# A change to a kernel

A Trainium2 kernel in Tile for eight cores. Each change is traced through the code before it is run; then its result is given, and at the end why.

## The inputs

From the reference program:

~~~python
kernel_name = 'mk_sandwich_d1_jaxref_r8_b0f2b5'
~~~

The reference program's inputs, by name, type and shape, before any split over the cores:

~~~text
L0_attn_x: bfloat16 [8, 256, 256]
L0_attn_Wq: bfloat16 [256, 256]
L0_attn_Wk: bfloat16 [256, 64]
L0_attn_Wv: bfloat16 [256, 64]
L0_attn_Wo: bfloat16 [256, 256]
L0_attn_b_out: bfloat16 [256]
L0_ffn_w_router: bfloat16 [8, 256]
L0_ffn_wg: bfloat16 [8, 640, 256]
L0_ffn_wu: bfloat16 [8, 640, 256]
L0_ffn_wd: bfloat16 [8, 256, 640]
L0_ffn_sg: bfloat16 [2, 640, 256]
L0_ffn_su: bfloat16 [2, 640, 256]
L0_ffn_sd: bfloat16 [2, 256, 640]
~~~

## The kernel

This version passes the check below.

~~~python
import numpy as np
import concourse.bass as bass
from concourse import mybir
F32 = mybir.dt.float32
BF = mybir.dt.bfloat16
H16 = mybir.dt.float16
ACT = mybir.ActivationFunctionType
ALU = mybir.AluOpType
AX = mybir.AxisListType
T, D, NH, NG, HD = 256, 256, 32, 8, 8
E, I = 8, 640
PMAX = 60000.0
FALLBACK = True
SCALE = 1.0 / np.sqrt(8.0)
NEG = -1.0e30
def input_shard_spec():
    return {"L0_attn_x": (("core_a", "core_b", "hbm"), None, None)}
def _consts():
    h = np.zeros((128, 1664), np.float32)
    h[:, 0:128] = np.eye(128)
    inv = 1.0 / 10000.0 ** (np.arange(0, HD, 2, dtype=np.float32) / HD)
    fr = np.outer(np.arange(T, dtype=np.float32), inv)
    p = np.arange(128)
    h[:, 128:128 + T] = np.cos(fr).T[p % 4]
    h[:, 128 + T:128 + 2 * T] = np.sin(fr).T[p % 4] * np.where(p % 8 < 4, -1.0, 1.0)[:, None]
    for k in range(4):
        h[:, 640 + 128 * k:768 + 128 * k] = ((p % 32) // 8 == k)[:, None]
        h[:, 1152 + 128 * k:1280 + 128 * k] = (p // 32 == k)[:, None]
    sel = np.zeros((128, 4, 128), np.float32)
    for j in range(4):
        for g in range(4):
            for d in range(8):
                sel[32 * g + 8 * j + d, j, 32 * g + d] = 1.0
    f = np.zeros((128, 142), np.float32)
    f[:, 0:128] = np.eye(128)
    for k in range(4):
        f[:, 128 + k] = (p % 32) // 8 == k
    f[:, 132] = p % 32 != 8
    f[:, 133] = -1.0 * (p % 32 == 8)
    for k in range(4):
        f[:, 134 + k] = p // 32 == k
    for tb in range(2):
        f[:, 138 + tb] = 1.0 / ((p + 128 * tb) * 2.0 ** -7 + 2.0 ** -14)
    b = np.zeros((128, 256), np.float32)
    b[:, 0:128] = np.where(p[None, :] > p[:, None], NEG, 0.0)
    b[:, 128:] = np.eye(128)
    return h, sel.reshape(128, 512), f, b
def kernel(tc, ins, outs):
    nc = tc.nc
    x_d = ins["L0_attn_x"]
    h_np, sel_np, f_np, b_np = _consts()
    import ml_dtypes
    ch_d = nc.inline_tensor(h_np.astype(np.float16), name="ch16")
    cs_d = nc.inline_tensor(sel_np.astype(np.float16), name="csel")
    cf_d = nc.inline_tensor(f_np, name="cf32")
    cb_d = nc.inline_tensor(b_np.astype(ml_dtypes.bfloat16), name="cbf")
    SYNC = mybir.DependencyInfo(mybir.DependencyClass.Sync, mybir.DependencyReason.DATA)
    with tc.sbuf_pool(name="w", bufs=1) as wp, tc.sbuf_pool(name="wk", bufs=3) as wk, \
            tc.psum_pool(name="ps", bufs=3) as ps:
        BUFS = {"s2": 3, "ms": 1, "pv": 1}
        def P(shape, dt, tag):
            return ps.tile(shape, dt, tag=tag, name=tag, bufs=BUFS[tag])
        def S2():
            return P([128, 2, 512], F32, "s2")
        MANUAL = {mybir.EngineType.PE, mybir.EngineType.Activation, mybir.EngineType.DVE, mybir.EngineType.Pool}
        msched = tc.manual_schedule(engines=MANUAL)
        msched.__enter__()
        res = wp.tile([128, 2, D + 2], BF, name="res")
        wz = wp.tile([128, 512], H16, name="wz")
        nc.vector.memset(wz[:], 0.0)
        wbank = P([128, 512], F32, "pv")
        def warm(n):
            for _ in range(n):
                nc.tensor.matmul(wbank[:], lhsT=wz[:, 0:128], rhs=wz[:], start=True, stop=True, skip_group_check=True)
        x_sb = wp.tile([128, 2, D], BF, name="x_sb")
        wq = wp.tile([128, 2, 256], BF, name="wq")
        wkk = wp.tile([128, 2, 64], BF, name="wkk")
        wv = wp.tile([128, 2, 64], BF, name="wv")
        ch = wp.tile([128, 640], H16, name="ch")
        cm = wp.tile([128, 2, 4, 128], H16, name="cm")
        cf = wp.tile([128, f_np.shape[1]], F32, name="cf")
        cb = wp.tile([128, 256], BF, name="cb")
        cs = wp.tile([128, 4, 128], H16, name="cs")
        wo = wp.tile([128, 2, 256], BF, name="wo")
        bo = wp.tile([1, 256], BF, name="bo")
        wr = wp.tile([8, 256], BF, name="wr")
        nc.sync.dma_start(out=x_sb[:, 0, :], in_=x_d[0, 0:128])
        nc.scalar.dma_start(out=wkk[:], in_=ins["L0_attn_Wk"].rearrange("(k p) c -> p k c", p=128))
        nc.sync.dma_start(out=wq[:], in_=ins["L0_attn_Wq"].rearrange("(k p) c -> p k c", p=128))
        nc.scalar.dma_start(out=ch[:], in_=ch_d[:, 0:640])
        nc.sync.dma_start(out=x_sb[:, 1, :], in_=x_d[0, 128:256])
        nc.scalar.dma_start(out=cm[:].rearrange("p a j t -> p (a j t)"), in_=ch_d[:, 640:1664])
        nc.sync.dma_start(out=wv[:], in_=ins["L0_attn_Wv"].rearrange("(k p) c -> p k c", p=128))
        def late_loads():
            nc.gpsimd.dma_start(out=wo[:], in_=ins["L0_attn_Wo"].rearrange("(k p) c -> p k c", p=128))
            nc.gpsimd.dma_start(out=bo[:], in_=ins["L0_attn_b_out"].rearrange("(o c) -> o c", o=1))
            nc.gpsimd.dma_start(out=cf[:], in_=cf_d[:, :])
            nc.gpsimd.dma_start(out=cb[:], in_=cb_d[:, :])
            nc.gpsimd.dma_start(out=wr[:], in_=ins["L0_ffn_w_router"][:, :])
            nc.gpsimd.dma_start(out=cs[:].rearrange("p j m -> p (j m)"), in_=cs_d[:, :])
        identh = ch[:, 0:128]
        cosT = ch[:, 128:128 + T]
        sinT = ch[:, 128 + T:128 + 2 * T]
        ident32 = cf[:, 0:128]
        lo = cf[:, 138:140]
        maskb = cb[:, 0:128]
        identb = cb[:, 128:256]
        nc.scalar.preload_act_table(ACT.Exp)
        nhalf = wp.tile([128, 2], F32, name="nhalf")
        nc.gpsimd.memset(nhalf[:], -0.5)
        econ = wp.tile([128, 8], F32, name="econ")
        nc.gpsimd.memset(econ[:], float(np.exp(1.0)))
        va = wp.tile([128, 2, NG, 9], H16, name="va")
        nc.gpsimd.memset(va[:, :, :, 8:9], 1.0)
        ones = wp.tile([1, 128], BF, name="ones")
        nc.gpsimd.memset(ones[:], 1.0)
        onec = wp.tile([128, 1], BF, name="onec")
        nc.gpsimd.memset(res[:, 0, D:D + 2], 0.0)
        nc.gpsimd.memset(onec[:], 1.0)
        rank = wp.tile([128, 8], F32, name="rank")
        for e in range(8):
            nc.gpsimd.memset(rank[:, e:e + 1], float(8 - e))
        warm(9)
        tri = wp.tile([128, 512], H16, name="tri")
        nc.gpsimd.memset(tri[:], 1.0)
        nc.gpsimd.affine_select(out=tri[:], in_=tri[:], pattern=[[0, 4], [1, 128]], compare_op=ALU.is_ge,
                                fill=0.0, base=0, channel_multiplier=-1)
        def ln_stats(src, name):
            mv = wk.tile([128, 2], F32, name=name + "mv")
            ve = wk.tile([128, 1], F32, name=name + "ve")
            rs = wk.tile([128, 1], F32, name=name + "rs")
            st = wk.tile([128, 6], F32, name=name + "st")
            first = nc.vector.bn_stats(out=st[:], in_=src)
            nc.vector.bn_aggr(out=mv[:], in_=st[:])
            nc.vector.tensor_scalar_add(out=ve[:], in0=mv[:, 1:2], scalar1=1e-5)
            nc.gpsimd.tensor_tensor(out=rs[:], in0=ve[:], in1=nhalf[:, 0:1], op=ALU.pow)
            return mv, rs, first
        wqk = wp.tile([128, 2, 2, 2, 256], BF, name="wqk")
        xnT = wp.tile([128, 2, T], H16, name="xnT")
        v1 = wq[:].rearrange("p k (h d) -> p k h d", d=8)
        kv = wkk[:].rearrange("p k (g d) -> p k g d", d=8)
        v2 = wqk[:, :, 1, 0, :].rearrange("p k (h d) -> p k h d", d=8)
        def ln1_apply(b, mv, rs):
            xn = wk.tile([128, D], H16, name="xn")
            nc.vector.tensor_scalar(out=xn[:], in0=x_sb[:, b, :], scalar1=mv[:, 0:1], scalar2=rs[:],
                                    op0=ALU.subtract, op1=ALU.mult)
            return xn
        def ln1_transpose(b, xn):
            tp = P([128, 2, 128], H16, "ms")
            for k in range(2):
                nc.tensor.transpose(tp[:, k, :], xn[:, 128 * k:128 * k + 128], identh)
            nc.scalar.copy(out=xnT[:, :, 128 * b:128 * b + 128], in_=tp[:])
        mv0, rs0, gate = ln_stats(x_sb[:, 0, :], "l1")
        for k in range(2):
            wka = wqk[:, k, 0, 1, :].rearrange("p (g j d) -> p g j d", g=8, j=4)
            wkr = wqk[:, k, 1, 1, :].rearrange("p (g j d) -> p g j d", g=8, j=4)
            nc.vector.tensor_copy(out=wka, in_=kv[:, k].unsqueeze(2).broadcast_to([128, 8, 4, 8]))
            nc.gpsimd.tensor_copy(out=wkr[:, :, :, 0:4], in_=kv[:, k, :, 4:8].unsqueeze(2).broadcast_to([128, 8, 4, 4]))
            nc.gpsimd.tensor_copy(out=wkr[:, :, :, 4:8], in_=kv[:, k, :, 0:4].unsqueeze(2).broadcast_to([128, 8, 4, 4]))
        nc.scalar.copy(out=v2[:, :, :, 0:4], in_=v1[:, :, :, 4:8])
        nc.scalar.copy(out=v2[:, :, :, 4:8], in_=v1[:, :, :, 0:4])
        xn0 = ln1_apply(0, mv0, rs0)
        ln1_transpose(0, xn0)
        warm(2)
        mv1, rs1, _ = ln_stats(x_sb[:, 1, :], "l1")
        xn1 = ln1_apply(1, mv1, rs1)
        late_loads()
        def tload(shape, name, src):
            t_ = wp.tile(shape, BF, name=name)
            i_ = nc.sync.dma_start_transpose(out=t_[:], in_=src)
            tc.add_manual_dep(i_.ins, gate.ins.name, SYNC, reason="weights after the first loads")
            return t_
        ffw = []
        for nm, e2 in [("s", 0)] + [("w", e) for e in range(4)]:
            g = tload([128, 2, 2 * I], f"{nm}g{e2}", ins[f"L0_ffn_{nm}g"][2 * e2:2 * e2 + 2].rearrange("e i h -> (e i) h"))
            u = tload([128, 2, 2 * I], f"{nm}u{e2}", ins[f"L0_ffn_{nm}u"][2 * e2:2 * e2 + 2].rearrange("e i h -> (e i) h"))
            d = tload([128, 5, 2 * D], f"{nm}d{e2}", ins[f"L0_ffn_{nm}d"][2 * e2:2 * e2 + 2].rearrange("e h i -> (e h) i"))
            ffw += [(g, u, d, 0), (g, u, d, 1)]
        qk = wp.tile([128, 2, 2, T], H16, name="qk")
        qbd = wp.tile([128, 2, 4, T], H16, name="qbd")
        kg = wp.tile([128, 2, 4, T], H16, name="kg")
        def project_pe(b):
            tsl = slice(128 * b, 128 * b + 128)
            pr = S2()
            prv = pr[:].rearrange("p a (q c t) -> p a q c t", q=2, c=2)
            for ar in (1, 0):
                for q in range(2):
                    for c in range(2):
                        for k in range(2):
                            w_ = wq[:, k, 128 * c:128 * c + 128] if (ar, q) == (0, 0) else wqk[:, k, ar, q, 128 * c:128 * c + 128]
                            nc.tensor.matmul(prv[:, ar, q, c, :], lhsT=w_, rhs=xnT[:, k, tsl], start=(k == 0), stop=(k == 1))
            return pr
        def rotary(b, pr):
            tsl = slice(128 * b, 128 * b + 128)
            r16 = wk.tile([128, 4, 128], H16, name="r16")
            nc.scalar.copy(out=r16[:], in_=pr[:, 1, :].rearrange("p (a t) -> p a t", a=4))
            t1 = wk.tile([128, 4, 128], H16, name="t1")
            nc.vector.tensor_tensor(out=t1[:], in0=pr[:, 0, :].rearrange("p (a t) -> p a t", a=4),
                                    in1=cosT[:, tsl].unsqueeze(1).broadcast_to([128, 4, 128]), op=ALU.mult)
            t2 = wk.tile([128, 4, 128], H16, name="t2")
            nc.vector.tensor_tensor(out=t2[:], in0=r16[:], in1=sinT[:, tsl].unsqueeze(1).broadcast_to([128, 4, 128]), op=ALU.mult)
            nc.vector.tensor_tensor(out=qk[:, :, :, tsl].rearrange("p q c t -> p (q c) t"), in0=t1[:], in1=t2[:], op=ALU.add)
            for hf in range(2):
                nc.vector.tensor_tensor(out=kg[:, hf, :, tsl], in0=qk[:, 1, hf, tsl].unsqueeze(1).broadcast_to([128, 4, 128]),
                                        in1=cm[:, 1], op=ALU.mult)
                nc.vector.tensor_tensor(out=qbd[:, hf, :, tsl], in0=qk[:, 0, hf, tsl].unsqueeze(1).broadcast_to([128, 4, 128]),
                                        in1=cm[:, 0], op=ALU.mult)
        def project_v(b):
            tsl = slice(128 * b, 128 * b + 128)
            v = P([128, 64], F32, "ms")
            for k in range(2):
                nc.tensor.matmul(v[:], lhsT=xnT[:, k, tsl], rhs=wv[:, k, :], start=(k == 0), stop=(k == 1))
            nc.scalar.copy(out=va[:, b, :, 0:8], in_=v[:].rearrange("p (g d) -> p g d", d=8))
        pr0 = project_pe(0)
        rotary(0, pr0)
        ln1_transpose(1, xn1)
        pr1 = project_pe(1)
        rotary(1, pr1)
        project_v(0)
        project_v(1)
        ctxT = wp.tile([128, 2, T], H16, name="ctxT")
        x1 = wp.tile([128, 2, D], F32, name="x1")
        xfT = wp.tile([128, 2, T], F32, name="xfT")
        xbT = wp.tile([128, 2, T], BF, name="xbT")
        every = wp.tile([128, 2, 8, D + 2], BF, name="every")
        okt = wp.tile([128, 2, NH], BF, name="okt")
        comb = wp.tile([128, 2, 8], F32, name="comb")
        wrT = wp.tile([128, 2, 8], F32, name="wrT")
        acc = wp.tile([128, 2, D], F32, name="acc")
        jobs = [[(0, u // 4, u % 4, 0), (0, (u + 1) // 4, (u + 1) % 4, 0)] for u in range(0, 8, 2)]
        jobs += [[(1, u // 4, u % 4, 0), (1, u // 4, u % 4, 1)] for u in range(8)]
        pts, pvt = {}, {}
        def S(i):
            st = S2()
            for z, (tb, hf, gg, sb) in enumerate(jobs[i]):
                nc.tensor.matmul(st[:, z, :], lhsT=kg[:, hf, gg, 128 * sb:128 * sb + 128],
                                 rhs=qbd[:, hf, :, 128 * tb:128 * tb + 128], start=True, stop=True, skip_group_check=True)
            pt = wk.tile([128, 2, 512], H16, name="pt", bufs=6)
            nc.scalar.activation(out=pt[:], in_=st[:], func=ACT.Exp, scale=float(SCALE))
            z0 = 0 if tb == 0 else 1
            sel = pt[:, z0:2, :].rearrange("p z (j t) -> p (z j) t", j=4)
            if i in (1, 2, 3):
                sel = pt[:, 1, :].rearrange("p (j t) -> p j t", j=4)
                nc.vector.tensor_tensor(out=pt[:, 0, :], in0=pt[:, 0, :], in1=tri[:], op=ALU.mult)
                z0 = 1
            nc.gpsimd.affine_select(out=sel, in_=sel, pattern=[[0, 4 * (2 - z0)], [1, 128]], compare_op=ALU.is_ge,
                                    fill=0.0, base=0, channel_multiplier=-1)
            pts[i] = pt
        def V(i):
            pt = pts[i]
            for z, (tb, hf, gg, sb) in enumerate(jobs[i]):
                if sb != tb:
                    continue
                if tb not in pvt:
                    pvt[tb] = P([128, NH, 9], F32, "pv")
                for j in range(4):
                    for s2 in range(tb + 1):
                        nc.tensor.matmul(pvt[tb][:, 16 * hf + 4 * gg + j, :], lhsT=pt[:, s2 if tb else z, 128 * j:128 * j + 128],
                                         rhs=va[:, s2, 4 * hf + gg, :], start=(s2 == 0), stop=(s2 == tb))
        def check(tb, rc):
            hi = wk.tile([128, NH], F32, name="hi")
            nc.vector.tensor_scalar(out=hi[:], in0=rc[:], scalar1=1.0 / PMAX, scalar2=None, op0=ALU.is_ge)
            nc.vector.scalar_tensor_tensor(out=okt[:, tb, :], in0=rc[:], scalar=lo[:, tb:tb + 1], in1=hi[:],
                                           op0=ALU.is_le, op1=ALU.mult)
        def post(tb, pv):
            tsl = slice(128 * tb, 128 * tb + 128)
            rc = wk.tile([128, NH], F32, name="rc")
            nc.vector.reciprocal(out=rc[:], in_=pv[:, :, 8])
            ctx = wk.tile([128, NH, 8], H16, name="ctx")
            nc.vector.tensor_tensor(out=ctx[:], in0=pv[:, :, 0:8], in1=rc[:].unsqueeze(2).broadcast_to([128, NH, 8]), op=ALU.mult)
            yield
            cp = P([128, 2, 128], H16, "ms")
            for k in range(2):
                nc.tensor.transpose(cp[:, k, :], ctx[:].rearrange("p h d -> p (h d)")[:, 128 * k:128 * k + 128], identh)
            nc.vector.tensor_copy(out=ctxT[:, :, tsl], in_=cp[:])
            yield
            ao = P([128, D], F32, "ms")
            nc.tensor.matmul(ao[:], lhsT=ones[:], rhs=bo[:], start=True, stop=False)
            for k in range(2):
                nc.tensor.matmul(ao[:], lhsT=ctxT[:, k, tsl], rhs=wo[:, k, :], start=False, stop=(k == 1))
            mv, rs, _ = ln_stats(ao[:], "l2")
            yield
            an = wk.tile([128, D], F32, name="an")
            nc.vector.tensor_scalar(out=an[:], in0=ao[:], scalar1=mv[:, 0:1], scalar2=rs[:], op0=ALU.subtract, op1=ALU.mult)
            nc.vector.tensor_tensor(out=x1[:, tb, :], in0=an[:], in1=x_sb[:, tb, :], op=ALU.add)
            mv, rs, _ = ln_stats(x1[:, tb, :], "l3")
            yield
            xnf = wk.tile([128, D], F32, name="xnf")
            nc.vector.tensor_scalar(out=xnf[:], in0=x1[:, tb, :], scalar1=mv[:, 0:1], scalar2=rs[:],
                                    op0=ALU.subtract, op1=ALU.mult)
            yield
            xp = P([128, 2, 128], F32, "ms")
            for k in range(2):
                nc.tensor.transpose(xp[:, k, :], xnf[:, 128 * k:128 * k + 128], ident32)
            nc.vector.tensor_copy(out=xbT[:, :, tsl], in_=xp[:])
            nc.vector.tensor_copy(out=xfT[:, :, tsl], in_=xp[:])
            yield
            lg = P([128, 8], F32, "ms")
            for k in range(2):
                nc.tensor.matmul(lg[:], lhsT=xfT[:, k, tsl], rhs=wrT[:, k, :], start=(k == 0), stop=(k == 1))
            nl = wk.tile([128, 8], F32, name="nl")
            nc.vector.tensor_scalar_mul(out=nl[:], in0=lg[:], scalar1=-1.0)
            sc = wk.tile([128, 8], F32, name="sc")
            nc.gpsimd.tensor_tensor(out=sc[:], in0=econ[:], in1=nl[:], op=ALU.pow)
            yield
            nc.vector.tensor_scalar_add(out=sc[:], in0=sc[:], scalar1=1.0)
            nc.vector.reciprocal(out=sc[:], in_=sc[:])
            cur = sc
            sels = []
            for r in range(2):
                mx = wk.tile([128, 1], F32, name="mx")
                nc.vector.reduce_max(out=mx[:], in_=cur[:], axis=AX.X)
                eq = wk.tile([128, 8], F32, name="eq")
                nc.vector.scalar_tensor_tensor(out=eq[:], in0=cur[:], scalar=mx[:], in1=rank[:], op0=ALU.is_equal, op1=ALU.mult)
                k1 = wk.tile([128, 1], F32, name="k1")
                nc.vector.reduce_max(out=k1[:], in_=eq[:], axis=AX.X)
                oh = wk.tile([128, 8], F32, name="oh")
                nc.vector.tensor_scalar(out=oh[:], in0=eq[:], scalar1=k1[:], scalar2=None, op0=ALU.is_equal)
                sels.append((mx, oh))
                if r == 0:
                    cur = wk.tile([128, 8], F32, name="cur2")
                    nc.vector.scalar_tensor_tensor(out=cur[:], in0=oh[:], scalar=-4.0, in1=sc[:], op0=ALU.mult, op1=ALU.add)
                yield
            tot = wk.tile([128, 1], F32, name="tot")
            nc.vector.tensor_tensor(out=tot[:], in0=sels[0][0][:], in1=sels[1][0][:], op=ALU.add)
            nc.vector.reciprocal(out=tot[:], in_=tot[:])
            sel = wk.tile([128, 8], F32, name="sel")
            nc.vector.tensor_tensor(out=sel[:], in0=sels[0][1][:], in1=sels[1][1][:], op=ALU.add)
            nc.vector.scalar_tensor_tensor(out=comb[:, tb, :], in0=sel[:], scalar=tot[:], in1=sc[:], op0=ALU.mult, op1=ALU.mult)
            yield
            check(tb, rc)
        def step(g, n=1):
            for _ in range(n):
                next(g, None)
        ORDER = [(0, 0), (1, 0), (2, 0), (0, 1), (1, 1), (2, 1), (3, 0), (4, 0), (3, 1), (4, 1)]
        def ffn(order):
            act = {}
            chunks = [(tb, 2 * p + q, c) for p, tb in order for q in range(2) for c in range(5)]
            pend = []
            seen = []
            def down(tb, n):
                if n == 0:
                    return
                ns = (0, 1) if n == 1 else (n,)
                y = P([128, D], F32, "ms" if len(seen) > 11 and len(seen) % 2 else "pv")
                seen.append(n)
                for m in ns:
                    _, _, dT, q = ffw[m]
                    for c in range(5):
                        nc.tensor.matmul(y[:], lhsT=act[tb, m, c], rhs=dT[:, c, D * q:D * q + D],
                                         start=(m == ns[0] and c == 0), stop=(m == n and c == 4))
                if n == 1:
                    nc.vector.tensor_copy(out=acc[:, tb, :], in_=y[:])
                else:
                    nc.vector.scalar_tensor_tensor(out=acc[:, tb, :], in0=y[:], scalar=comb[:, tb, n - 2:n - 1],
                                                   in1=acc[:, tb, :], op0=ALU.mult, op1=ALU.add)
                if n == 9:
                    final[0](tb)
            for i in range(0, len(chunks), 4):
                gu = S2()
                grp = chunks[i:i + 4]
                for z, (tb, n, c) in enumerate(grp):
                    gT, uT, _, q = ffw[n]
                    for a, w in ((0, gT), (1, uT)):
                        for k in range(2):
                            nc.tensor.matmul(gu[:, a, 128 * z:128 * z + 128], lhsT=w[:, k, I * q + 128 * c:I * q + 128 * c + 128],
                                             rhs=xbT[:, k, 128 * tb:128 * tb + 128], start=(k == 0), stop=(k == 1))
                m = 128 * len(grp)
                s_ = wk.tile([128, 512], BF, name="silu")
                nc.scalar.activation(out=s_[:, 0:m], in_=gu[:, 0, 0:m], func=ACT.Silu)
                a_ = wk.tile([128, 512], BF, name="act", bufs=10)
                nc.vector.tensor_tensor(out=a_[:, 0:m], in0=s_[:, 0:m], in1=gu[:, 1, 0:m], op=ALU.mult)
                for z, key in enumerate(grp):
                    act[key] = a_[:, 128 * z:128 * z + 128]
                if pend:
                    down(*pend.pop(0))
                for tb, n, c in grp:
                    if c == 4:
                        pend.append((tb, n))
                yield
            for key in pend:
                down(*key)
        final = [None]
        def exchange(every, res, f):
            with tc.collective(replica_groups=[list(range(8))], shared_outs=[every[:]], sems=2) as cc:
                def fin(tb):
                    mv, rs, _ = ln_stats(acc[:, tb, :], "l4")
                    fn = wk.tile([128, D], F32, name="fn")
                    nc.vector.tensor_scalar(out=fn[:], in0=acc[:, tb, :], scalar1=mv[:, 0:1], scalar2=rs[:],
                                            op0=ALU.subtract, op1=ALU.mult)
                    nc.vector.tensor_tensor(out=res[:, tb, 0:D], in0=fn[:], in1=x1[:, tb, :], op=ALU.add)
                    cc.remote_dma_broadcast_einops(every[:, tb], res[:, tb, :], remote_sem=cc.sems[tb], repeat="R p f -> S p R f")
                    cc.wait_inc(cc.sems[tb], 16, acquire=[every[:, tb]])
                    nc.sync.dma_start(out=outs[0].rearrange("r (b p) d -> b p r d", p=128)[tb], in_=every[:, tb, :, 0:D])
                final[0] = fin
                for _ in f:
                    pass
        for i in range(4):
            S(i)
        wrp = P([128, 2, 8], BF, "ms")
        for k in range(2):
            nc.tensor.transpose(wrp[:, k, :], wr[:, 128 * k:128 * k + 128], identb[0:8, 0:8])
        nc.vector.tensor_copy(out=wrT[:], in_=wrp[:])
        S(4)
        V(0)
        S(5)
        V(1)
        S(6)
        V(2)
        S(7)
        V(3)
        p0 = post(0, pvt[0])
        step(p0)
        S(8)
        step(p0)
        V(4)
        S(9)
        step(p0)
        V(5)
        S(10)
        V(6)
        step(p0)
        S(11)
        V(7)
        step(p0)
        V(8)
        V(9)
        idle = S2()
        for _ in range(3):
            nc.tensor.matmul(idle[:, 0, :], lhsT=wz[:, 0:128], rhs=wz[:], start=True, stop=True, skip_group_check=True)
        V(10)
        step(p0)
        V(11)
        p1 = post(1, pvt[1])
        f = ffn(ORDER)
        for n0, n1 in [(0, 1), (1, 1), (0, 1), (1, 1), (2, 1), (1, 1), (0, 1), (0, 1), (0, 1), (0, 1), (0, 1), (0, 1), (0, 1)]:
            step(p1, n1)
            step(p0, n0)
            step(f)
        okf = wp.tile([128, 1], F32, name="okf")
        nc.vector.reduce_sum(out=okf[:], in_=okt[:].rearrange("p a b -> p (a b)"), axis=AX.X)
        nc.vector.tensor_scalar(out=res[:, 1, D:D + 2], in0=okf[:].broadcast_to([128, 2]), scalar1=float(2 * NH), scalar2=None,
                                op0=ALU.not_equal)
        exchange(every, res, f)
        msched.__exit__(None, None, None)
        anyb = wp.tile([128, 1], BF, name="anyb")
        nc.vector.reduce_max(out=anyb[:], in_=every[:, 1, :, D], axis=AX.X)
        okp = P([1, 1], F32, "ms")
        nc.tensor.matmul(okp[:], lhsT=anyb[:], rhs=onec[:], start=True, stop=True)
        bad = wp.tile([1, 1], mybir.dt.int32, name="bad")
        nc.vector.tensor_copy(out=bad[:], in_=okp[:])
        def safe_attention(tb, kaug, pv):
            tsl = slice(128 * tb, 128 * tb + 128)
            nj = 4 if tb == 0 else 2
            for hf in range(2):
                mt = wp.tile([128, 4, 128], BF, name=f"m{tb}{hf}")
                nc.gpsimd.memset(mt[:], 0.0)
                for gg in range(4):
                    rows = slice(32 * gg, 32 * gg + 32)
                    for j0 in range(0, 4, nj):
                        s_ = S2()[:, 0, :].rearrange("p (j s) -> p j s", j=nj)
                        nc.tensor.matmul(s_[:, :, 128 * tb:128 * tb + 128], lhsT=identb,
                                         rhs=maskb.unsqueeze(1).broadcast_to([128, nj, 128]),
                                         start=True, stop=True, skip_group_check=True)
                        for jj in range(nj):
                            nc.tensor.matmul(s_[:, jj, :], lhsT=qbd[rows, hf, j0 + jj, tsl], rhs=qk[rows, 1, hf, 0:512 // nj],
                                             start=False, stop=True, skip_group_check=True)
                        nc.vector.reduce_max(out=mt[:, j0:j0 + nj, 32 * gg + 8], in_=s_, axis=AX.X)
                rp = P([128, 4, 128], F32, "ms")
                for j in range(4):
                    nc.tensor.matmul(rp[:, j, :], lhsT=cs[:, j, :], rhs=qk[:, 0, hf, tsl], start=True, stop=False)
                    nc.tensor.matmul(rp[:, j, :], lhsT=mt[:, j, :], rhs=identb, start=False, stop=True)
                qa = wk.tile([128, 4, 128], H16, name="qa")
                nc.scalar.copy(out=qa[:], in_=rp[:])
                for gg in range(4):
                    rows = slice(32 * gg, 32 * gg + 32)
                    pts = []
                    for sb in range(tb + 1):
                        st = S2()
                        nc.tensor.matmul(st[:, 0, :], lhsT=kaug[rows, hf, 128 * sb:128 * sb + 128], rhs=qa[rows],
                                         start=True, stop=True)
                        pt = wk.tile([128, 4, 128], H16, name="spt", bufs=6)
                        nc.scalar.activation(out=pt[:], in_=st[:, 0, :].rearrange("p (j t) -> p j t", j=4), func=ACT.Exp, scale=float(SCALE))
                        if sb == tb:
                            nc.gpsimd.affine_select(out=pt[:], in_=pt[:], pattern=[[0, 4], [1, 128]], compare_op=ALU.is_ge,
                                                    fill=0.0, base=0, channel_multiplier=-1)
                        pts.append(pt)
                    for j in range(4):
                        h = 16 * hf + 4 * gg + j
                        for sb in range(tb + 1):
                            nc.tensor.matmul(pv[:, h, :], lhsT=pts[sb][:, j, :], rhs=va[:, sb, 4 * hf + gg, :],
                                             start=(sb == 0), stop=(sb == tb))
        if FALLBACK:
            unsafe = nc.values_load(bad[0:1, 0:1], min_val=0, max_val=128)
            with tc.If(unsafe > 0, preferred_fallthrough_block=False, name="unsafe"):
                kaug = wp.tile([128, 2, T], H16, name="kaug")
                nc.vector.tensor_scalar(out=kaug[:], in0=qk[:, 1], scalar1=cf[:, 132:133], scalar2=cf[:, 133:134],
                                        op0=ALU.mult, op1=ALU.add)
                for tb in range(2):
                    pv = P([128, NH, 9], F32, "pv")
                    safe_attention(tb, kaug, pv)
                    for _ in post(tb, pv):
                        pass
                res2 = wp.tile([128, 2, D + 2], BF, name="res2")
                nc.vector.memset(res2[:, :, D:D + 2], 0.0)
                every2 = wp.tile([128, 2, 8, D + 2], BF, name="every2")
                exchange(every2, res2, ffn(ORDER))
~~~

## The check

Each version is built for the chip and then run in the instruction-level simulator with its race detector on. The run must end, and the outputs must be finite and agree with the reference within bounds. A version can fail by a data race, a semaphore race, a deadlock, NaN or inf, wrong values, a read of memory that it has not written, or a refusal by the build. The simulator fills memory that was never written with NaN and refuses most reads of bytes that still belong to an earlier tile. Tile gives a tile its slot at its first write; tiles of one tag take their slots in the order in which the code first writes them, while other ready work may be reordered; a deadlock over slots is found when the kernel is built.

## Change 1, to the kernel above

~~~diff
--- before.py
+++ after.py
@@ -289,17 +289,18 @@
             nc.vector.tensor_scalar(out=xnf[:], in0=x1[:, tb, :], scalar1=mv[:, 0:1], scalar2=rs[:],
                                     op0=ALU.subtract, op1=ALU.mult)
             yield
-            xp = P([128, 2, 128], F32, "ms")
+            xl = P([128, 512], F32, "ms")
+            xp = xl[:, 0:256].rearrange("p (k t) -> p k t", k=2)
             for k in range(2):
                 nc.tensor.transpose(xp[:, k, :], xnf[:, 128 * k:128 * k + 128], ident32)
-            nc.vector.tensor_copy(out=xbT[:, :, tsl], in_=xp[:])
-            nc.vector.tensor_copy(out=xfT[:, :, tsl], in_=xp[:])
-            yield
-            lg = P([128, 8], F32, "ms")
+            nc.vector.tensor_copy(out=xbT[:, :, tsl], in_=xp)
+            nc.vector.tensor_copy(out=xfT[:, :, tsl], in_=xp)
+            yield
+            lg = xl[:, 256:264]
             for k in range(2):
-                nc.tensor.matmul(lg[:], lhsT=xfT[:, k, tsl], rhs=wrT[:, k, :], start=(k == 0), stop=(k == 1))
+                nc.tensor.matmul(lg, lhsT=xfT[:, k, tsl], rhs=wrT[:, k, :], start=(k == 0), stop=(k == 1))
             nl = wk.tile([128, 8], F32, name="nl")
-            nc.vector.tensor_scalar_mul(out=nl[:], in0=lg[:], scalar1=-1.0)
+            nc.vector.tensor_scalar_mul(out=nl[:], in0=lg, scalar1=-1.0)
             sc = wk.tile([128, 8], F32, name="sc")
             nc.gpsimd.tensor_tensor(out=sc[:], in0=econ[:], in1=nl[:], op=ALU.pow)
             yield
@@ -356,6 +357,12 @@
                                                    in1=acc[:, tb, :], op0=ALU.mult, op1=ALU.add)
                 if n == 9:
                     final[0](tb)
+            def gate_up(grp, s_, gu, m):
+                a_ = wk.tile([128, 512], BF, name="act", bufs=10)
+                nc.vector.tensor_tensor(out=a_[:, 0:m], in0=s_[:, 0:m], in1=gu[:, 1, 0:m], op=ALU.mult)
+                for z, key in enumerate(grp):
+                    act[key] = a_[:, 128 * z:128 * z + 128]
+            prev = None
             for i in range(0, len(chunks), 4):
                 gu = S2()
                 grp = chunks[i:i + 4]
@@ -368,16 +375,20 @@
                 m = 128 * len(grp)
                 s_ = wk.tile([128, 512], BF, name="silu")
                 nc.scalar.activation(out=s_[:, 0:m], in_=gu[:, 0, 0:m], func=ACT.Silu)
-                a_ = wk.tile([128, 512], BF, name="act", bufs=10)
-                nc.vector.tensor_tensor(out=a_[:, 0:m], in0=s_[:, 0:m], in1=gu[:, 1, 0:m], op=ALU.mult)
-                for z, key in enumerate(grp):
-                    act[key] = a_[:, 128 * z:128 * z + 128]
+                if prev:
+                    gate_up(*prev)
                 if pend:
                     down(*pend.pop(0))
-                for tb, n, c in grp:
-                    if c == 4:
-                        pend.append((tb, n))
+                if prev:
+                    for tb, n, c in prev[0]:
+                        if c == 4:
+                            pend.append((tb, n))
+                prev = (grp, s_, gu, m)
                 yield
+            gate_up(*prev)
+            for tb, n, c in prev[0]:
+                if c == 4:
+                    pend.append((tb, n))
             for key in pend:
                 down(*key)
         final = [None]
@@ -414,29 +425,28 @@
         S(8)
         step(p0)
         V(4)
+        step(p0)
         S(9)
-        step(p0)
         V(5)
         S(10)
+        step(p0)
         V(6)
-        step(p0)
         S(11)
         V(7)
-        step(p0)
         V(8)
         V(9)
         idle = S2()
         for _ in range(3):
             nc.tensor.matmul(idle[:, 0, :], lhsT=wz[:, 0:128], rhs=wz[:], start=True, stop=True, skip_group_check=True)
         V(10)
-        step(p0)
+        step(p0, 2)
         V(11)
         p1 = post(1, pvt[1])
         f = ffn(ORDER)
-        for n0, n1 in [(0, 1), (1, 1), (0, 1), (1, 1), (2, 1), (1, 1), (0, 1), (0, 1), (0, 1), (0, 1), (0, 1), (0, 1), (0, 1)]:
+        for n0, n1 in [(1, 1), (0, 1), (0, 1), (1, 1), (2, 1), (1, 1), (0, 1), (0, 1), (0, 1), (0, 1), (0, 1), (0, 1), (0, 1)]:
             step(p1, n1)
+            step(f)
             step(p0, n0)
-            step(f)
         okf = wp.tile([128, 1], F32, name="okf")
         nc.vector.reduce_sum(out=okf[:], in_=okt[:].rearrange("p a b -> p (a b)"), axis=AX.X)
         nc.vector.tensor_scalar(out=res[:, 1, D:D + 2], in0=okf[:].broadcast_to([128, 2]), scalar1=float(2 * NH), scalar2=None,
~~~

### Trace

**1. Hunks.**
- `post`, transposes: `xp` becomes a view of columns 0:256 of a new `xl` `[128, 512]` F32, tag `ms` (bufs 1). `lg` becomes `xl[:, 256:264]` instead of its own `ms` tile.
- `ffn`: the `act` tile and gate multiply move into `gate_up`, run one trip later through `prev`. The appends to `pend` move with them, and a tail follows the loop.
- Main order: `step(p0)` calls move around S(9), V(5), S(10), V(6), V(7) and V(10).
- Loop: a new pair list, with `step(f)` now before `step(p0, n0)`.

**2. Size and operands of `xl`.** 512 × 4 = 2048 bytes is one 2 KiB bank, so tag `ms` keeps its single bank. Eight banks remain in use: s2 3 × 2, ms 1, pv 1. `xp[:, k, :]` is 128 columns and `lg` is 8 columns at byte 1024, 4-byte aligned. PE writes them and DVE reads them, one PSUM input each. Columns 264:512 are never read.

**3. Does the `lg` matmul destroy `xp`?** Its `start=(k == 0)` clears the written bits of the whole bank. The Trainium skill's PSUM page says that bits are cleared but data is not, and that only a still-open group suffers. The transposes are complete, and nothing reads `xp` after the two copies. For `lg`, k=0 overwrites and k=1 adds, with no other PE write to the bank between them.

**4. Is the bank shared by PE and DVE at the same moment?** `lg` needs `rhs=wrT` and `lhsT=xfT[:, k, tsl]`. `xfT` is written by the second of the two DVE copies out of `xp`. The skill calls VectorE's queue strict FIFO, and the wait on the second copy's completion comes behind the first. `nl` reads `lg` after the k=1 matmul through the tile's dependency. No overlap remains.

**5. Does holding `xl` across a yield deadlock the `ms` slot?** If another `ms` tile were first written on PE between the transposes and `lg`, it would wait for `xl`'s release, which needs the later `lg`. The steps of `post` are: 1 ctx, 2 cp, 3 ao, 4 an/x1, 5 xnf, 6 xp, 7 lg, 8 and 9 selection, 10 comb, 11 check.

For p0, the calls before the loop give: step 1 after V(3), 2 after S(8), 3 after V(4), 4 after S(10), 5 and 6 after V(10). Then come V(11) (pv), p1 step 1 (no PSUM tile) and f trip 1 (s2 only, `pend` empty), and p0 step 7. No `ms` tile lies between.

For p1, one step per trip: step 6 in trip 6, step 7 at the head of trip 7. Between them lie f trip 6 and p0 step 11. Trip 6 may call `down`, whose tag is `"ms" if len(seen) > 11 and ...`. Step 7 below shows that `seen` has one entry then, so the tag is pv. The slot is free of intruders.

The other `ms` lives: p0 `ao` spans steps 3 to 4 across S(9), V(5), S(10), none in `ms`. p1 `cp` in trip 2 comes after p0's `nl` of trip 1, already earlier on DVE. p1 `ao` spans trips 3 to 4, with only f trip 3 between.

**6. Are all steps of p0 and p1 still run?** p0 has 6 before the loop and 1 + 1 + 2 + 1 = 5 in it, making 11, so `check(0, rc)` runs in trip 6. p1 gets 13 calls for 11 steps. `okt` is complete before `reduce_sum`.

**7. `ffn` by hand.** Trip 1 makes group 0 (n0 c0–3), with no gate. Trip 2 gates group 0 and appends nothing. Trip 3 gates group 1 (n0 c4, n1 c0–2) and appends (0,0). Trip 4 gates group 2, pops n=0, which returns, and appends (0,1). Trip 5 gates group 3 and runs `down(0,1)`, whose keys through n1 c4 were gated in trip 4. Trip 6 gates group 4 and runs `down(0,2)`.

Within each shifted trip the order gate, down, append is the old one, so the number of `act` tiles alive against bufs=10 is unchanged. Last: 100 chunks make 25 full groups; trip 25 gates group 23, then the tail gates group 24, appends (1,9) and drains `pend`.

**8. Is `comb` read before it is written?** `down(0,2)` in trip 6 reads `comb[:, 0, 0:1]`. p0 step 10 runs at the end of trip 5 (n0 = 2 gives steps 9 and 10). One trip earlier would have been a fault; it is not. For tb 1, n2 c4 is chunk 44, group 11, gated in trip 13 and popped in trip 14; p1 step 10 is in trip 10.

**9. Is `xbT` ready?** f trip 1 reads tb 0, written in p0 step 6 before it. Chunk 30 is the first of tb 1, group 7, trip 8; p1 step 6 is in trip 6.

**10. Slots of `gu` and `silu`.** Both have three buffers and are now alive for two trips. Trip g+3 reuses group g's slot, whose gate is traced in the next trip, before it. At the start, gu 0, 1, 2 take the slots of S(10), S(11) and `idle`, whose accesses precede. `down` on PE uses acts gated in earlier trips. No cycle between PE, Act and DVE forms.

**11. Moved attention steps.** V(4) first writes pv's second tile; pvt[0]'s readers (p0 step 1) are traced before it. p0 step 3's `pow` on Pool now precedes S(9)'s affine_select; its chain is ao on PE, placed before S(9), then DVE. Step 4's `pow` follows S(10)'s select, and no earlier instruction waits on it. `pt` has 6 buffers: S(10) follows V(4), and S(11) follows V(5). All are met. The first pv use by `down` is trip 5, after p1 step 1 has read pvt[1].

**12. Final tile and fallback.** Group 19 holds (0,9)'s c4, gated in trip 21, after the 13 loop trips, so `final[0]` is set by then. In the fallback `post` runs alone, and `xl` meets no other `ms` tile between its uses.

**13. Weighing.** The riskiest new access is `lg` in the bank of `xp`, kept over a yield. It closes by `lhsT=xfT[:, k, tsl]` for the order and by the pair list for the slot. The next riskiest, `comb` in trip 6, closes by the `(2, 1)` entry. No fault was found, so the forecast is a pass, with small doubt left for builder checks that are not printed.

Verdict before the run: it passes the check (chance of passing: 93 in 100).

### Result

The version passed the check.

## Why change 1 passed

A near version deadlocked:

~~~text
concourse.bass_interp.DeadlockException: Deadlock detected!
Tile ms_555 (needed by I-556, InstMatmult from kernel.py::274) is waiting for a slot of tag 'ms' (without tag= or offset=, a tile's tag is its name) of pool 'ps' (bufs=1); all of that tag's slots are held by ms_519.
If the tiles on a line above must be live at the same time, raise bufs= for their tag or give some of them another tag.
Core 0, ins I-557, InstMatmult from kernel.py::274 deadlocked waiting for instruction I-556, InstMatmult from kernel.py::274 to start in instruction I-557
[cut]
~~~

From that version to this one:

~~~diff
--- before.py
+++ after.py
@@ -444,5 +444,5 @@
         p1 = post(1, pvt[1])
         f = ffn(ORDER)
-        for n0, n1 in [(0, 1), (1, 1), (0, 1), (1, 1), (2, 1), (1, 1), (0, 1), (0, 1), (0, 1), (0, 1), (0, 1), (0, 1), (0, 1)]:
+        for n0, n1 in [(1, 1), (0, 1), (0, 1), (1, 1), (2, 1), (1, 1), (0, 1), (0, 1), (0, 1), (0, 1), (0, 1), (0, 1), (0, 1)]:
             step(p1, n1)
             step(f)
~~~

It could break most easily in tag `ms`, which has one slot (`"ms": 1`). `xl` is now written by the p0 transposes in step 6 of `post` and stays needed by `lg = xl[:, 256:264]` in step 7, after a `yield`. Six p0 steps run before the loop, so step 7 is the first p0 call inside it. Step 2 of p1 writes `cp`, also tag `ms`.

Here the pair list begins `(1, 1)`. Trip 1 runs p1 step 1, which writes no PSUM tile, then p0 step 7, so `lg` is issued and `nl` read before p1 writes `cp` in trip 2.

The near version begins `(0, 1), (1, 1)`. In trip 2 `step(p1, n1)` reaches the `cp` transposes before `step(p0, n0)` reaches `lg`. `cp` waits for the slot; its holder is released only after the `lg` matmuls, which stand later on the same PE order.

The message fits: "all of that tag's slots are held by ms_519", which is p0's `xl`, the one `ms` tile still in use in that trip. Line 274, counted back from line 289 at the head of the first hunk of change 1, is the `cp` transpose, so ms_555 is `cp`. I-557 waits on I-556 at the same source line, as two transposes of one loop would. The rule, that a tile waits for a held slot, is stated by the message; `bufs` and the order come from the code.

On a chip. No chip run of this version is shown, and a pass in the simulator leaves that open.

The trace in hindsight. The forecast was right. Step 5 decided it: "p1 `cp` in trip 2 comes after p0's `nl` of trip 1" is what the near version lacked.

Step 10 is false in one index: "Trip g+3 reuses group g's slot". With trip 1 making group 0, group g+3 is made in trip g+4; the gate is in trip g+2, so the closing holds. Step 11 is false in "V(4) first writes pv's second tile": `wbank` and `pvt[0]` come first, so `pvt[1]` is the third.

The recounts in steps 5 to 9 stand: 11 p0 steps, 100 chunks, 25 groups, `comb` written in trip 5 and read in trip 6. The pass settles the doubt about builder checks in step 13, since each version is built before it is run.

To carry over. When two uses of a one-slot PSUM tag are merged into one tile that lives across a `yield`, list in issue order everything between the first write and the last use, every step of the other interleaved generators and the code between them included, and check that none first writes a tile of that tag.
